# A change to a kernel

A Trainium2 kernel in raw Bass. Each change is traced through the code before it is run; then its result is given, and at the end why.

## The inputs

From the reference program:

~~~python
kernel_name = 'mk_seq_postln_d1_jaxref_r8_ddb7d6'
~~~

The reference program's inputs, by name, type and shape:

~~~text
L0_attn_x: float32 [2, 1024, 128]
L0_attn_norm_m_w: float32 [128]
L0_attn_in_proj_w: float32 [512, 128]
L0_attn_conv_w: float32 [256, 1, 4]
L0_attn_conv_b: float32 [256]
L0_attn_x_proj_w: float32 [33, 256]
L0_attn_dt_w: float32 [256, 1]
L0_attn_dt_b: float32 [256]
L0_attn_A_log: float32 [256, 16]
L0_attn_D_skip: float32 [256]
L0_attn_out_proj_w: float32 [128, 256]
L0_attn_norm_attn_w: float32 [128]
L0_attn_q_w: float32 [128, 128]
L0_attn_k_w: float32 [64, 128]
L0_attn_v_w: float32 [64, 128]
L0_attn_o_w: float32 [128, 128]
L0_attn_norm_ffn_w: float32 [128]
L0_attn_gate_w: float32 [341, 128]
L0_attn_up_w: float32 [341, 128]
L0_attn_down_w: float32 [128, 341]
L0_ffn_w1: float32 [128, 512]
L0_ffn_b1: float32 [512]
L0_ffn_w2: float32 [512, 128]
L0_ffn_b2: float32 [128]
~~~

## The kernel

This version passes the check below. Parts that the changes do not touch are left out, as marked.

~~~python
import concourse.bass as bass
from concourse import mybir
from contextlib import ExitStack
BATCH, SEQ, D = 2, 1024, 128
DI, NSTATE, DCONV = 256, 16, 4
HEADS, KV, HD = 4, 2, 32
FFN, MLP = 341, 512
CT = 512
NC = SEQ // CT
NH = DI // 128
NS, DS = 4, 32
NG, DG = NSTATE // NS, DI // DS
QT = SEQ // 128
FM = [128, 128, FFN - 256]
MM = MLP // 128
EPS_RMS, EPS_LN = 1e-6, 1e-5
W_COLS = {"in": 512, "xp": 2 * 33, "nm": 1, "na": 1, "nf": 1, "cb": 2, "dtw": 2, "dtb": 2, "dsk": 2,
          "b1": 4, "alog": 32, "out": 256, "q": 128, "k": 64, "v": 64, "o": 128, "gate": FFN,
          "up": FFN, "down": 384, "w1": 512, "w2": 512}
C_COLS = {"ident": 128, "center": 128, "mean": 128, "selD": 4 * 128, "sum": 32, "mask": 128, "ones": 128,
# ... lines 21 to 30 left out
SIGNALS = {
    "a_ready": 1, "nega_ready": 1, "square_ready": 8, "meansq_ready": 8, "log_ready": 8, "rstd_ready": 8, "xn_ready": 2,
# ... lines 33 to 45 left out
    "rden_ready": 2, "attn_stored": 2,
    "oproj_ready": 2, "h2_ready": 2, "xn3_ready": 2,
    "gateup_ready": 6, "gtanh_ready": 6, "gsilu_ready": 6, "swiglu_ready": 6,
    "down_ready": 2, "h3_ready": 2, "sum_ready": 2, "centered_ready": 2, "ln1_ready": 2, "ln1bias_ready": 2,
# ... lines 50 to 52 left out
def build(nc, x, wts, cst, convw, b2, out):
# ... lines 54 to 57 left out
    with ctx:
# ... lines 59 to 64 left out
        def W(name, a=0, b=None):
            at, n = W_AT[name]
            return w_sb[:, at + a:at + (n if b is None else b)]
        def C(name):
            at, n = C_AT[name]
            return c_sb[:, at:at + n]
# ... lines 71 to 79 left out
        wgate_sb = sb("wgate_sb", [128, FFN])
        wup_sb = sb("wup_sb", [128, FFN])
        wdown_sb = sb("wdown_sb", [128, 3, D])
# ... lines 83 to 89 left out
        x_sb = sb("x_sb", [128, SEQ])
        rstd_sb = sb("rstd_sb", [128, NC, CT])
        xn_sb = sb("xn_sb", [128, DCONV - 1 + SEQ])
        xs_sb = sb("xs_sb", [128, NC, NH, CT])
        zs_sb = sb("zs_sb", [128, NC, NH, CT])
        bc_sb = sb("bc_sb", [128, NC, CT], bf16)
        selbc_sb = sb("selbc_sb", [128, 32, 32], bf16)
        dt_sb = sb("dt_sb", [128, NC, NH, CT])
        e_sb = sb("e_sb", [128, NC, NH, CT])
        l_sb = sb("l_sb", [128, NC, NH, CT])
        delta_sb = sb("delta_sb", [128, NC, NH, CT])
        du_sb = sb("du_sb", [128, NC, NH, CT])
        brep_sb = sb("brep_sb", [128, NC, NG, CT])
        crep_sb = sb("crep_sb", [128, NC, NG, CT])
# ... lines 104 to 110 left out
        v_sb, th_sb = drive_sb, state_sb[:, 0:4, :]
# ... lines 112 to 116 left out
        h1_sb = zs_sb[:, 0, :, :].rearrange("p a t -> p (a t)")
        xn2_sb = e_sb[:, 0, :, :].rearrange("p a t -> p (a t)")
        attn_sb = l_sb[:, 1, :, :].rearrange("p a t -> p (a t)")
# ... lines 120 to 122 left out
        rest_sb = drive_sb[:, :, :].rearrange("p (c w) t -> p c w t", c=NC)
# ... lines 124 to 132 left out
        negmax_sb = sb("negmax_sb", [128, QT * HEADS])
        maxpart_sb = sb("maxpart_sb", [128, NC, 16, 2], bf16)
        rden_sb = rstd_sb
        h2_sb = du_sb[:, 0, :, :].rearrange("p a t -> p (a t)")
        swi_sb = brep_sb[:, :, 0:3, :]
        s_sb = delta_sb[:, 0, :, :]
        ln1_sb = delta_sb[:, 1, :, :]
        gelu_sb = crep_sb
        stats_sb = sb("stats_sb", [128, QT, 6])
        mv_sb = sb("mv_sb", [128, QT, 2])
        lv_sb = sb("lv_sb", [128, QT])
        spare_sb = sb("spare_sb", [128, 1])
        rs2_sb = sb("rs2_sb", [128, QT])
        ps = ctx.enter_context(nc.psum_tensor("ps", [128, 8 * CT], fp32))
        def bank(k, a=0, b=CT, rows=slice(0, 128)):
            return ps[rows, k * CT + a:k * CT + b]
        DU_BANK = [2, 6]
        XPROJ_BANK = [4, 6]
        B_BANK, C_BANK = [2, 0, 6, 6], [4, 4, 6, 6]
# ... lines 152 to 159 stand in the diff
        x_loaded = sem("x_loaded")
        out_free = sem("out_free")
        setup_dve = sem("setup_dve")
        setup_pool = sem("setup_pool")
        S = {name: sem(name) for name in SIGNALS}
        def twice(tile):
            return tile.rearrange("p (w t) -> p w t", w=1).to_broadcast([128, 2, CT])
        def turns(b):
            return lambda name, k: b * SIGNALS[name] + k
        def stack_target(u):
            c, m, pair = stack_unit(u)
            at = slice(c * CT, (c + 1) * CT)
            return kstack[0:96, m, :, at] if pair == 0 else qstack[0:96, m, 2 * pair - 2:2 * pair, at]
        block = ctx.enter_context(nc.Block())
        N_SETUP_DVE = 3
        @block.sync
        def _(sp):
            sp.dma_start(x_sb[:, :], x[:, 0:SEQ]).then_inc(x_loaded, 16)
            sp.dma_start(c_sb[:, :], cst).then_inc(consts_loaded, 16)
# ... lines 179 to 183 left out
            for b in range(BATCH):
                n = (b + 1) % BATCH
                sp.wait_ge(S["sum_ready"], NC * (b + 1))
                sp.dma_start(x_sb[:, :], x[:, n * SEQ:(n + 1) * SEQ]).then_inc(x_loaded, 16)
# ... lines 188 to 191 left out
        def _(pool):
# ... lines 193 to 196 left out
            nc.gpsimd.tensor_scalar(wbc_sb[:, :, :, :],
                                    W("xp").rearrange("p (h n) -> p h n", h=NH)[:, :, 0:32]
                                    .rearrange("p h (a n) -> p h a n", a=1).to_broadcast([128, NH, 3, 32]),
                                    0.5, 1.0, ALU.mult, ALU.mult)
            for h in range(NH):
                nc.gpsimd.tensor_scalar(wdt_sb[:, h, :], W("xp", 33 * h + 32, 33 * h + 33).to_broadcast([128, 128]),
                                        0.5, 1.0, ALU.mult, ALU.mult)
            nc.gpsimd.tensor_scalar(dskh_sb[:, :], W("dsk"), 0.5, 1.0, ALU.mult, ALU.mult)
            pool.wait_ge(consts_loaded, 16)
            for n, scale in ((0, 0.5), (1, 1.0)):
                last = nc.gpsimd.tensor_scalar(selbc_sb[:, 16 * n:16 * n + 16, :],
                                               C("sum")[:, 16 * n:16 * n + 16].rearrange("p (n a) -> p n a", a=1)
                                               .to_broadcast([128, 16, 32]), scale, 1.0, ALU.mult, ALU.mult)
            last.then_inc(setup_pool, 1)
            pool.wait_ge(rest_loaded, 16)
            pool.wait_ge(consts_loaded, 16)
            nc.gpsimd.tensor_scalar(wout_sb[:, :, :].rearrange("p h n -> p (h n)"), W("out"), 0.5, 1.0, ALU.mult,
                                    ALU.mult)
            nc.gpsimd.tensor_scalar(wq_sb[:, :], W("q"), W("na"), float(HD) ** -0.5, ALU.mult, ALU.mult)
            nc.gpsimd.tensor_scalar(wk_sb[:, :, :].rearrange("p (k r) d -> p k r d", k=KV),
                                    W("k").rearrange("p (k a d) -> p k a d", k=KV, a=1)
                                    .to_broadcast([128, KV, HEADS // KV, HD]), W("na"), 1.0, ALU.mult, ALU.mult)
            nc.gpsimd.tensor_scalar(wv_sb[:, :], W("v"), W("na"), 1.0, ALU.mult, ALU.mult)
            nc.gpsimd.tensor_scalar(wgate_sb[:, :], W("gate"), W("nf"), 1.0, ALU.mult, ALU.mult)
            nc.gpsimd.tensor_scalar(wup_sb[:, :], W("up"), W("nf"), 1.0, ALU.mult, ALU.mult)
            nc.gpsimd.tensor_scalar(wdown_sb[:, :, :].rearrange("p h n -> p (h n)"), W("down"), 0.5, 1.0, ALU.mult,
                                    ALU.mult)
            nc.gpsimd.tensor_copy(identb[:, :], C("ident"))
            nc.gpsimd.tensor_copy(maskb[:, :], C("mask")).then_inc(setup_pool, 1)
            with pool.Fori(0, BATCH) as b:
                count = turns(b)
                pool.wait_ge(S["delta_ready"], count("delta_ready", 2))
                nc.gpsimd.tensor_tensor(du_sb[:, 1, :, :], delta_sb[:, 1, :, :], xs_sb[:, 1, :, :],
                                        ALU.mult).then_inc(S["du1_ready"], 1)
                for k in range(32):
# ... lines 232 to 240 left out
                    nc.gpsimd.tensor_tensor(hc_sb[:, slot:slot + 2, :], state_sb[:, st:st + 2, :],
                                            twice(crep_sb[:, c, ng, :]), ALU.mult).then_inc(S["hc_ready"], 1)
                for c in range(NC):
                    at = slice(c * CT, (c + 1) * CT)
# ... lines 245 to 247 left out
                for c in range(NC):
                    pool.wait_ge(S["ln1_ready"], count("ln1_ready", c + 1))
                    nc.gpsimd.tensor_tensor(s_sb[:, c, :], ln1_sb[:, c, :], b2_sb[:, :].to_broadcast([128, CT]),
                                            ALU.add).then_inc(S["ln1bias_ready"], 1)
        @block.scalar
        def _(act):
            act.wait_ge(setup_pool, 1)
            def squares(src, k):
                nc.scalar.activation(sq_sb[:, k % 2, :], src, ACT.Square).then_inc(S["square_ready"], 1)
            def rstd(count, k, eps):
                act.wait_ge(S["meansq_ready"], count("meansq_ready", k + 1))
                nc.scalar.activation(log_sb[:, k % 2, :], bank(MEANSQ[k]), ACT.Ln,
                                     bias=eps_sb[:, eps:eps + 1]).then_inc(S["log_ready"], 1)
                act.wait_ge(S["log_ready"], count("log_ready", k + 1))
                nc.scalar.activation(rstd_sb[:, k % 2, :], log_sb[:, k % 2, :], ACT.Exp,
                                     scale=-0.5).then_inc(S["rstd_ready"], 1)
            def first_squares(x_loads, k):
                act.wait_ge(x_loaded, x_loads)
                for c in range(NC):
                    squares(x_sb[:, c * CT:(c + 1) * CT], k + c)
            act.preload_act_table_set(LN_EXP)
            first_squares(16, 0)
            for c in range(NC):
                rstd(turns(0), c, 0)
            with act.Fori(0, BATCH) as b:
                count = turns(b)
                act.wait_ge(loaded, 32)
                nc.scalar.activation(a_sb[:, :], W("alog"), ACT.Exp).then_inc(S["a_ready"], 1)
                act.preload_act_table_set("exp_and_others")
                act.wait_ge(setup_dve, N_SETUP_DVE)
                def tanh_x(u):
                    act.wait_ge(S["inproj_ready"], count("inproj_ready", u + 1))
                    half = u % 2
                    nc.scalar.activation(v_sb[:, u, :], bank(IN_BANK[u]), ACT.Identity, bias=W("cb", half, half + 1))
                    nc.scalar.activation(th_sb[:, u, :], bank(IN_BANK[u]), ACT.Tanh, scale=0.5,
                                         bias=cbh_sb[:, half:half + 1]).then_inc(S["tanh_ready"], 1)
                def tanh_z(u):
                    act.wait_ge(S["inproj_ready"], count("inproj_ready", u + 1))
                    nc.scalar.activation(zs_sb[:, u // 2 - 2, u % 2, :], bank(IN_BANK[u]), ACT.Tanh,
                                         scale=0.5).then_inc(S["tanh_ready"], 1)
                def bc_part1(c):
                    act.wait_ge(S["bcraw_ready"], count("bcraw_ready", c + 1))
                    nc.scalar.activation(bc1_sb[0:96, c, :], bank(XPROJ_BANK[c], rows=slice(0, 96)),
# ... lines 291 to 302 left out
                def log1p(c):
                    act.wait_ge(S["expabs_ready"], count("expabs_ready", c + 1))
                    nc.scalar.activation(l_sb[:, c, :, :], e_sb[:, c, :, :], ACT.Ln,
                                         bias=C("ones")[:, 0:1]).then_inc(S["log1p_ready"], 1)
# ... lines 307 to 362 left out
                def store_stack(u):
                    act.wait_ge(S["stack_ready"], count("stack_ready", u + 1))
                    nc.scalar.activation(stack_target(u), banks(4 + 2 * (u % 2), 2, rows=slice(0, 96)),
                                         ACT.Copy).then_inc(S["stack_a_stored"], 1)
                act.wait_ge(S["h1_ready"], count("h1_ready", 1))
                squares(h1_sb[:, 0:CT], 2)
                rstd(count, 2, 0)
# ... lines 370 to 372 left out
                squares(h1_sb[:, CT:], 3)
                store_stack(0)
                rstd(count, 3, 0)
# ... lines 376 to 381 left out
                def max_rows(c):
                    act.wait_ge(S["scores_ready"], count("scores_ready", 19 + 15 * c))
                    nc.scalar.activation(qstack[96:98, 0, 0:2, c * CT:(c + 1) * CT],
                                         banks(ROW_BANK[c], 2, rows=slice(96, 98)), ACT.Copy).then_inc(S["maxrow_a_stored"], 1)
                def exponential(v):
                    c, j, h, q0 = st_unit(v)
                    act.wait_ge(S["scorest_ready"], count("scorest_ready", v + 1))
                    if v >= 8:
                        act.wait_ge(S["pv_ready"], count("pv_ready", v // 4 - 1))
                    if v >= 24:
                        act.wait_ge(S["probsum_ready"], count("probsum_ready", v // 4 - 5))
                    nc.scalar.activation(pt_sb[:, v // 4 % 2, h, q0:CT], bank(st_bank(v), q0, CT),
                                         ACT.Exp).then_inc(S["probs_ready"], 1)
                def inverse_sum(c):
                    if c == 0:
                        act.wait_ge(S["pv_ready"], count("pv_ready", 4))
                    else:
                        act.wait_ge(S["den_ready"], count("den_ready", 1))
                    nc.scalar.activation(log_sb[:, c, :], bank(7), ACT.Ln).then_inc(S["logden_ready"], 1)
                    act.wait_ge(S["logden_ready"], count("logden_ready", c + 1))
                    nc.scalar.activation(rden_sb[:, c, :], log_sb[:, c, :], ACT.Exp,
                                         scale=-1.0).then_inc(S["rden_ready"], 1)
                max_rows(0)
                for v in range(16):
# ... lines 406 to 430 stand in the diff
                    m = u % MM
# ... lines 432 to 438 stand in the diff
                    rstd(count, 8 + c, 0)
                act.wait_ge(S["meanvar_ready"], count("meanvar_ready", 8))
                nc.scalar.activation(lv_sb[:, :], mv_sb[:, :, 1], ACT.Ln,
                                     bias=eps_sb[:, 1:2]).then_inc(S["logvar_ready"], 1)
                act.wait_ge(S["logvar_ready"], count("logvar_ready", 1))
                nc.scalar.activation(rs2_sb[:, :], lv_sb[:, :], ACT.Exp,
                                     scale=-0.5).then_inc(S["rstd2_ready"], 1)
        @block.vector
        def _(dve):
            nc.vector.memset(kstack[96:98, 0, :, :], 1.0)
            dve.wait_ge(loaded, 32)
            nc.vector.tensor_scalar(win_sb[:, :], W("in"), W("nm"), None, ALU.mult).then_inc(setup_dve, 1)
            nc.vector.tensor_scalar(cbh_sb[:, :], W("cb"), 0.5, None, ALU.mult).then_inc(setup_dve, 1)
            dve.wait_ge(setup_dve, 2)
            for j in range(DCONV):
                last = nc.vector.tensor_tensor(wconv_sb[:, j, :], win_sb[:, 0:DI], convw_sb[:, j, :], ALU.mult)
            last.then_inc(setup_dve, 1)
            assert N_SETUP_DVE == 3
            def first_norm(count, x_loads, k):
                dve.wait_ge(x_loaded, x_loads)
                for c in range(NC):
                    dve.wait_ge(S["rstd_ready"], count("rstd_ready", k + c + 1))
                    nc.vector.tensor_tensor(xn_sb[:, DCONV - 1 + c * CT:DCONV - 1 + (c + 1) * CT],
                                            x_sb[:, c * CT:(c + 1) * CT], rstd_sb[:, c, :],
                                            ALU.mult).then_inc(S["xn_ready"], 1)
            first_norm(turns(0), 16, 0)
            with dve.Fori(0, BATCH) as b:
                count = turns(b)
                dve.wait_ge(setup_pool, 2)
                def gate_x(u):
                    dve.wait_ge(S["tanh_ready"], count("tanh_ready", u + 1))
                    nc.vector.scalar_tensor_tensor(out=xs_sb[:, u // 2, u % 2, :], in0=th_sb[:, u, :], scalar=1.0,
                                                   in1=v_sb[:, u, :], op0=ALU.add,
                                                   op1=ALU.mult).then_inc(S["gated_ready"], 1)
                def gate_z(u):
                    dve.wait_ge(S["tanh_ready"], count("tanh_ready", u + 1))
                    zs = zs_sb[:, u // 2 - 2, u % 2, :]
                    nc.vector.scalar_tensor_tensor(out=zs, in0=zs, scalar=1.0, in1=bank(IN_BANK[u]), op0=ALU.add,
                                                   op1=ALU.mult).then_inc(S["gated_ready"], 1)
                def dt(c):
                    dve.wait_ge(S["dtraw_ready"], count("dtraw_ready", c + 1))
                    for h in range(NH):
                        nc.vector.tensor_scalar(dt_sb[:, c, h, :], bank(XPROJ_BANK[c] + 1), W("dtw", h, h + 1),
                                                W("dtb", h, h + 1), ALU.mult, ALU.add).then_inc(S["dtpre_ready"], 1)
                def bc_rest(c):
                    dve.wait_ge(S["bc1_ready"], count("bc1_ready", c + 1))
                    nc.vector.scalar_tensor_tensor(out=bcrest_sb[0:96, c, :], in0=bc1_sb[0:96, c, :],
                                                   scalar=C("less1")[0:96, :],
                                                   in1=bank(XPROJ_BANK[c], rows=slice(0, 96)), op0=ALU.mult,
                                                   op1=ALU.add).then_inc(S["bcrest_ready"], 1)
                def bc_parts(c):
                    dve.wait_ge(S["bc2_ready"], count("bc2_ready", c + 1))
                    nc.vector.scalar_tensor_tensor(out=bc_sb[0:96, c, :], in0=bc2_sb[0:96, c, :],
                                                   scalar=C("less2")[0:96, :], in1=bcrest_sb[0:96, c, :],
                                                   op0=ALU.mult, op1=ALU.add).then_inc(S["bcparts_ready"], 1)
# ... lines 494 to 497 left out
                def round_u(c):
                    dve.wait_ge(S["expabs_ready"], count("expabs_ready", c + 1))
                    nc.vector.tensor_scalar(u_sb[:, c, :, :], e_sb[:, c, :, :], 1.0, None,
                                            ALU.add).then_inc(S["u_ready"], 1)
                def residue(c):
                    dve.wait_ge(S["u_ready"], count("u_ready", c + 1))
                    nc.vector.scalar_tensor_tensor(out=u_sb[:, c, :, :], in0=u_sb[:, c, :, :], scalar=-1.0,
                                                   in1=e_sb[:, c, :, :], op0=ALU.add,
                                                   op1=ALU.subtract).then_inc(S["resid_ready"], 1)
                def relu_log(c):
                    dve.wait_ge(S["log1p_ready"], count("log1p_ready", c + 1))
                    nc.vector.scalar_tensor_tensor(out=delta_sb[:, c, :, :], in0=dt_sb[:, c, :, :], scalar=0.0,
                                                   in1=l_sb[:, c, :, :], op0=ALU.max,
                                                   op1=ALU.add).then_inc(S["relulog_ready"], 1)
# ... lines 512 to 516 left out
                nc.vector.tensor_scalar(nega_sb[:, :], a_sb[:, :], -1.0, None, ALU.mult).then_inc(S["nega_ready"], 1)
# ... lines 518 to 530 left out
                nc.vector.tensor_tensor(du_sb[:, 0, :, :], delta_sb[:, 0, :, :], xs_sb[:, 0, :, :],
                                        ALU.mult).then_inc(S["du0_ready"], 1)
# ... lines 533 to 538 left out
                def drive(k):
# ... lines 540 to 547 left out
                    nc.vector.tensor_tensor(drive_sb[:, slot:slot + 2, :], banks(DU_BANK[k // 4 % 2], 2),
                                            twice(brep_sb[:, c, ng, :]), ALU.mult).then_inc(S["drive_ready"], 1)
                def finish_y(k):
                    h, c = k // NC, k % NC
                    dve.wait_ge(S["hc_summed"], count("hc_summed", 32 * h + 8 * c + 24))
                    nc.vector.scalar_tensor_tensor(out=y_sb[:, c, h, :], in0=xs_sb[:, c, h, :],
                                                   scalar=dskh_sb[:, h:h + 1], in1=bank(4 + c), op0=ALU.mult,
                                                   op1=ALU.add).then_inc(S["yskip_ready"], 1)
                    dve.wait_ge(S["yskip_ready"], count("yskip_ready", k + 1))
                    nc.vector.tensor_tensor(y_sb[:, c, h, :], y_sb[:, c, h, :], zs_sb[:, c, h, :],
                                            ALU.mult).then_inc(S["y_ready"], 1)
                def add_mamba(c):
                    dve.wait_ge(S["outproj_ready"], count("outproj_ready", c + 1))
                    nc.vector.tensor_tensor(h1_sb[:, c * CT:(c + 1) * CT], x_sb[:, c * CT:(c + 1) * CT], bank(2 + c),
                                            ALU.add).then_inc(S["h1_ready"], 1)
                drive(0)
                for i in range(64):
# ... lines 565 to 576 left out
                    nc.vector.tensor_tensor_scan(state_sb[:, i % NST, :], decay_sb[:, i % NDEC, :],
                                                 drive_sb[:, i % NDRV, :], first,
                                                 ALU.mult, ALU.add).then_inc(S["state_ready"], 1)
# ... lines 580 to 589 left out
                def attention_norm(c):
                    dve.wait_ge(S["rstd_ready"], count("rstd_ready", 2 + c + 1))
                    nc.vector.tensor_tensor(xn2_sb[:, c * CT:(c + 1) * CT], h1_sb[:, c * CT:(c + 1) * CT],
                                            rstd_sb[:, c, :], ALU.mult).then_inc(S["xn2_ready"], 1)
# ... lines 594 to 598 left out
                def store_stack(u):
                    dve.wait_ge(S["stack_ready"], count("stack_ready", u + 1))
                    nc.vector.tensor_copy(stack_target(u), banks(4 + 2 * (u % 2), 2, rows=slice(0, 96))
# ... lines 602 to 615 left out
                def max_rows(c):
                    dve.wait_ge(S["scores_ready"], count("scores_ready", 19 + 15 * c))
                    nc.vector.tensor_copy(qstack[96:98, 0, 2:4, c * CT:(c + 1) * CT],
                                          banks(ROW_BANK[c] + 2, 2, rows=slice(96, 98))
                                          ).then_inc(S["maxrow_b_stored"], 1)
                def weighted_values(c):
                    dve.wait_ge(S["rden_ready"], count("rden_ready", c + 1))
                    nc.vector.tensor_tensor(attn_sb[:, c * CT:(c + 1) * CT], rden_sb[:, c, :], bank(6),
                                            ALU.mult).then_inc(S["attn_stored"], 1)
                for n in range(QT * HEADS):
                    K = (n // HEADS + 1) * 128
                    dve.wait_ge(S["scores_ready"], count("scores_ready", n + n // 18 + 1))
                    nc.vector.tensor_reduce(negmax_sb[:, n:n + 1], ps[:, scores_bank(n) * CT:scores_bank(n) * CT + K], AX.X,
                                            ALU.max, negate=True).then_inc(S["max_ready"], 1)
                    if n in (4, 7):
                        store_stack(n)
                    if n == 3:
                        rest(1)
                    if n == 14:
                        dve.wait_ge(S["v_ready"], count("v_ready", 1))
                        nc.vector.tensor_copy(vt_sb[:, :, :].rearrange("p a n -> p (a n)"),
                                              bank(4)).then_inc(S["v_stored"], 1)
                    if n % 16 == 15:
                        max_parts(n // 16)
# ... lines 640 to 645 stand in the diff
                    probs = pt_sb[:, g % 2, :, q0:CT]
                    dve.wait_ge(S["probs_ready"], count("probs_ready", 4 * g + 4))
                    if g == 4:
                        nc.vector.tensor_copy(probsum_sb[:, :, :], probs).then_inc(S["probsum_ready"], 1)
                    else:
# ... lines 651 to 685 stand in the diff
                    nc.vector.bn_stats(stats_sb[:, t, :], bank(6 + t // 4, (t % 4) * 128, (t % 4) * 128 + 128)
                                       ).then_inc(S["stats_ready"], 1)
                dve.wait_ge(S["stats_ready"], count("stats_ready", QT))
                nc.vector.memset(spare_sb[:, :], 0.0)
                for t in range(QT):
                    nc.vector.bn_aggr(mv_sb[:, t, :], stats_sb[:, t, :]).then_inc(S["meanvar_ready"], 1)
                first_norm(count, 16 * b + 32, 8)
                dve.wait_ge(S["rstd2_ready"], count("rstd2_ready", 1))
                dve.wait_ge(S["meanvar_ready"], count("meanvar_ready", 8))
                dve.wait_ge(out_free, 16 * b + 16)
                for t in range(QT):
                    last = nc.vector.tensor_scalar(out_sb[:, t, :],
                                                   bank(6 + t // 4, (t % 4) * 128, (t % 4) * 128 + 128),
                                                   mv_sb[:, t, 0:1], rs2_sb[:, t:t + 1], ALU.subtract, ALU.mult)
                last.then_inc(S["out_ready"], 1)
        @block.tensor
        def _(pe):
            mm = nc.tensor.matmul
            def meansq(count, k):
                pe.wait_ge(S["square_ready"], count("square_ready", k + 1))
                mm(bank(MEANSQ[k]), C("mean"), sq_sb[:, k % 2, :], start=True,
                   stop=True).then_inc(S["meansq_ready"], 1)
            pe.wait_ge(consts_loaded, 16)
            for c in range(NC):
                meansq(turns(0), c)
            with pe.Fori(0, BATCH) as b:
                count = turns(b)
# ... lines 713 to 719 stand in the diff
                        pe.wait_ge(S["crep0_stored"], count("crep0_stored", 2))
                    if u > 5:
                        pe.wait_ge(S["gated_ready"], count("gated_ready", u))
                    if u < 4:
                        for j in range(DCONV):
                            last = mm(bank(IN_BANK[u]), wconv_sb[:, j, half * 128:(half + 1) * 128],
                                      xn_sb[:, c * CT + j:c * CT + j + CT], start=(j == 0), stop=(j == DCONV - 1))
                    else:
                        last = mm(bank(IN_BANK[u]), win_sb[:, DI + half * 128:DI + (half + 1) * 128],
                                  xn_sb[:, DCONV - 1 + c * CT:DCONV - 1 + (c + 1) * CT], start=True, stop=True)
                    last.then_inc(S["inproj_ready"], 1)
                def x_proj_dt(c):
                    pe.wait_ge(S["gated_ready"], count("gated_ready", 2 * c + 2))
                    for h in range(NH):
                        last = mm(bank(XPROJ_BANK[c] + 1), wdt_sb[:, h, :], xs_sb[:, c, h, :], start=(h == 0),
                                  stop=(h == NH - 1))
                    last.then_inc(S["dtraw_ready"], 1)
                def x_proj_bc(c):
                    for h in range(NH):
                        last = mm(bank(XPROJ_BANK[c], rows=slice(0, 96)),
                                  wbc_sb[:, h, :, :].rearrange("p a n -> p (a n)"), xs_sb[:, c, h, :],
                                  start=(h == 0), stop=(h == NH - 1))
                    last.then_inc(S["bcraw_ready"], 1)
                def spread_b(k):
# ... lines 744 to 750 left out
                    for w in range(2):
                        n = 4 * (2 * (k % 2) + w)
                        last = mm(bank(B_BANK[k] + w), selbc_sb[0:96, n:n + 4, :].rearrange("p n r -> p (n r)"),
                                  bc_sb[0:96, c, :], start=True, stop=True)
                    last.then_inc(S["brep_ready"], 1)
                def spread_c(k):
# ... lines 757 to 763 left out
                    for w in range(2):
                        n = 16 + 4 * (2 * (k % 2) + w)
                        last = mm(bank(C_BANK[k] + w), selbc_sb[0:96, n:n + 4, :].rearrange("p n r -> p (n r)"),
                                  bc_sb[0:96, c, :], start=True, stop=True)
                    last.then_inc(S["crep_ready"], 1)
# ... lines 769 to 780 left out
                def spread(q, k, src, ready):
                    pr, c, _, _ = scan_tile(8 * q)
                    for s in range(2):
                        h, j = (2 * pr + s) // 4, (2 * pr + s) % 4
                        last = mm(bank(k + s), C("selD")[:, 128 * j:128 * j + 128], src[:, c, h, :], start=True,
                                  stop=True)
                    last.then_inc(S[ready], 1)
                def out_proj(c):
# ... lines 789 to 791 left out
                    pe.wait_ge(S["y_ready"], count("y_ready", NC + c + 1))
                    for h in range(NH):
                        last = mm(bank(2 + c), wout_sb[:, h, :], y_sb[:, c, h, :], start=(h == 0), stop=(h == NH - 1))
                    last.then_inc(S["outproj_ready"], 1)
                def qk(c):
# ... lines 797 to 799 left out
                    xn2 = xn2_sb[:, c * CT:(c + 1) * CT]
                    mm(bank(2 * c), wq_sb[:, :], xn2, start=True, stop=True)
                    mm(bank(2 * c + 1), wk_sb[:, :, :].rearrange("p a n -> p (a n)"), xn2, start=True,
                       stop=True).then_inc(S["qk_ready"], 1)
                def values():
                    pe.wait_ge(S["stack_a_stored"], count("stack_a_stored", 8))
                    for t in range(QT):
                        last = mm(bank(4, 64 * t, 64 * t + 64), xn2_sb[:, t * 128:(t + 1) * 128], wv_sb[:, :],
                                  start=True, stop=True)
                    last.then_inc(S["v_ready"], 1)
# ... lines 810 to 824 left out
                for i in range(64):
# ... lines 826 to 838 left out
                    if i == 60:
                        meansq(count, 2)
# ... lines 841 to 851 left out
                    mm(bank(4 + c, rows=slice(32 * j, 32 * j + 32)), C("sum"), hc_sb[:, i % NHC, :],
# ... lines 853 to 855 left out
                def scores(n):
# ... lines 857 to 861 left out
                    if n == 6:
                        pe.wait_ge(S["rest1_ready"], count("rest1_ready", NC))
# ... lines 864 to 872 left out
                    for k0 in range(0, K, CT):
                        k1 = min(k0 + CT, K)
                        mm(bank(scores_bank(n) + k0 // CT, 0, k1 - k0), qstack[0:96, 0, h, i * 128:(i + 1) * 128],
                           kstack[0:96, 0, h // 2, k0:k1], start=True, stop=(k1 < K))
                    mm(bank(scores_bank(n) + k0 // CT, k1 - k0 - 128, k1 - k0), identb[:, :], maskb[:, :],
                       start=False, stop=True).then_inc(S["scores_ready"], 1)
                def max_rows(c):
# ... lines 880 to 883 left out
                    for h in range(HEADS):
                        for i in range(4):
                            last = mm(bank(ROW_BANK[c] + h, i * 128, (i + 1) * 128, rows=slice(96, 98)),
                                      maxpart_sb[:, c, i * HEADS + h, :], identb[:, :], start=True, stop=True)
                    last.then_inc(S["scores_ready"], 1)
                def scores_t(v):
# ... lines 890 to 903 left out
                    at = slice(c * CT + q0, (c + 1) * CT)
                    mm(o, kstack[0:98, 0, h // 2, j * 128:(j + 1) * 128], qstack[0:98, 0, h, at], start=True,
                       stop=False)
                    last = mm(o, kstack[0:96, 1, h // 2, j * 128:(j + 1) * 128], qstack[0:96, 1, h, at], start=False,
                              stop=(j < 4 * c))
                    if j >= 4 * c:
                        last = mm(bank(st_bank(v), q0, q0 + 128), maskb[:, :], identb[:, :], start=False, stop=True)
                    last.then_inc(S["scorest_ready"], 1)
                def weighted(g):
                    c, j, _, q0 = st_unit(4 * g)
                    pe.wait_ge(S["probs_ready"], count("probs_ready", 4 * g + 4))
                    if g == 4:
                        pe.wait_ge(S["attn_stored"], count("attn_stored", 1))
                    for k in (6, 7) if c == 0 else (6,):
                        for h in range(HEADS):
                            kv = h // (HEADS // KV)
                            last = mm(bank(k, q0, CT, rows=slice(32 * h, 32 * h + 32)),
                                      vt_sb[:, j, kv * HD:(kv + 1) * HD] if k == 6 else C("ones")[:, 0:32],
                                      pt_sb[:, g % 2, h, q0:CT], start=(j == 0), stop=(j == 4 * c + 3))
                    last.then_inc(S["pv_ready"], 1)
                def stack(u):
                    c, m, pair = stack_unit(u)
                    which, parts = (1, K_PARTS) if pair == 0 else (0, Q_PARTS)
                    pe.wait_ge(S["part3_ready" if m else "part2_ready"], count("part3_ready" if m else "part2_ready", c + 1))
                    if u >= 2:
                        pe.wait_ge(S[stack_reader(u - 2)], count(stack_reader(u - 2), stack_reads(u - 2)))
                    for e in range(2):
                        row = 64 * e if pair == 0 else 64 * (pair - 1) + 32 * e
                        rows = slice(row, row + 32)
                        for g, n in enumerate(parts[m]):
# ... lines 934 to 939 stand in the diff
                qk(1)
                for n in range(18):
                    scores(n)
                    if 3 <= n < 12:
                        stack(n)
                    if n == 12:
                        values()
                max_rows(0)
                for v in range(16):
                    scores_t(v)
                    if v + 18 < 32:
                        scores(v + 18)
                    if v % 4 == 3 and v > 3:
                        weighted(v // 4 - 1)
                max_rows(1)
                weighted(3)
                for g in range(4, 12):
                    for v in range(4 * g, 4 * g + 4):
# ... lines 958 to 1004 stand in the diff
                for c in range(NC):
                    pe.wait_ge(S["gelu_ready"], count("gelu_ready", MM * (c + 1)))
                    pe.wait_ge(S["ln1bias_ready"], count("ln1bias_ready", c + 1))
                    for t in range(4):
                        o = bank(6 + c, t * 128, (t + 1) * 128)
                        for m in range(MM):
                            mm(o, gelu_sb[:, c, m, t * 128:(t + 1) * 128], W("w2", m * 128, (m + 1) * 128),
                               start=(m == 0), stop=False)
                        last = mm(o, s_sb[:, c, t * 128:(t + 1) * 128], C("ident"), start=False, stop=True)
                    last.then_inc(S["mlpout_ready"], 1)
def scan_tile(i):
    return i // 16, (i // 8) % 2, (i // 2) % 4, i % 2
def stack_unit(u):
    return u // 6, u // 3 % 2, u % 3
def stack_reader(u):
    return "stack_b_stored" if u in (1, 4, 7) else "stack_a_stored"
def stack_reads(u):
    return sum(stack_reader(v) == stack_reader(u) for v in range(u + 1))
# ... lines 1023 to 1031 left out
def kernel(**inputs):
# ... lines 1033 to 1038 left out
    down = np.zeros((384, D), np.float32)
    down[:FFN] = f["attn_down_w"].T
    alog = f["attn_A_log"].reshape(DG, DS, NG, NS).transpose(3, 1, 0, 2).reshape(128, DG * NG)
    parts = {
        "in": f["attn_in_proj_w"].T, "xp": halves(f["attn_x_proj_w"].T, 2), "out": halves(f["attn_out_proj_w"].T, 2),
        "q": f["attn_q_w"].T, "k": f["attn_k_w"].T, "v": f["attn_v_w"].T, "o": f["attn_o_w"].T,
        "gate": f["attn_gate_w"].T, "up": f["attn_up_w"].T, "down": halves(down, 3),
        "w1": f["ffn_w1"], "w2": halves(f["ffn_w2"], 4),
# ... lines 1047 to 1054 left out
    consts = {
        "ident": eye, "center": eye - np.float32(1 / 128), "mean": np.full((128, 128), 1 / 128, np.float32),
# ... lines 1057 to 1073 left out
~~~

## The check

Each version is built for the chip and then run in the instruction-level simulator with its race detector on. The run must end, and the outputs must be finite and agree with the reference within bounds. A version can fail by a data race, a semaphore race, a deadlock, NaN or inf, wrong values, a read of memory that it has not written, or a refusal by the build. The simulator fills memory that was never written with NaN and refuses most reads of bytes that still belong to an earlier tile.

## Change 1, to the kernel above

~~~diff
--- before.py
+++ after.py
@@ -152,8 +152,9 @@
         IN_BANK = [0, 1, 2, 3, 2, 5, 5, 5]
         def banks(k, n, rows=slice(0, 128)):
             return ps[rows, k * CT:(k + n) * CT].rearrange("p (w t) -> p w t", w=n)
+        OPROJ_BANK = [7, 6]
         ROW_BANK = [4, 0]
-        MEANSQ = [4, 5, 4, 2, 6, 7, 6, 7, 4, 5]
+        MEANSQ = [4, 5, 4, 2, 7, 7, 6, 7, 0, 1]
         loaded = sem("loaded")
         rest_loaded = sem("rest_loaded")
         consts_loaded = sem("consts_loaded")
@@ -406,25 +407,30 @@
                     exponential(v)
                 max_rows(1)
                 inverse_sum(0)
+                def swiglu_squares(c):
+                    act.wait_ge(S["h2_ready"], count("h2_ready", c + 1))
+                    squares(h2_sb[:, c * CT:(c + 1) * CT], 4 + c)
                 for v in range(16, 48):
                     exponential(v)
+                    if v == 27:
+                        swiglu_squares(0)
+                    if v == 35:
+                        rstd(count, 4, 0)
                 inverse_sum(1)
-                for c in range(NC):
-                    act.wait_ge(S["h2_ready"], count("h2_ready", c + 1))
-                    squares(h2_sb[:, c * CT:(c + 1) * CT], 4 + c)
-                    rstd(count, 4 + c, 0)
+                swiglu_squares(1)
+                rstd(count, 5, 0)
                 act.preload_act_table_set("exp_and_others")
                 for u in range(6):
                     rows = slice(0, FM[u % 3])
                     act.wait_ge(S["gateup_ready"], count("gateup_ready", u + 1))
                     if u >= 4:
                         act.wait_ge(S["gsilu_ready"], count("gsilu_ready", u - 3))
-                    nc.scalar.activation(th_sb[rows, u % 4, :], bank(2 * (u % 2), rows=rows), ACT.Tanh,
+                    nc.scalar.activation(th_sb[rows, u % 4, :], bank(2 * (u % 3), rows=rows), ACT.Tanh,
                                          scale=0.5).then_inc(S["gtanh_ready"], 1)
                 act.preload_act_table_set(LN_EXP)
                 for c in range(NC):
                     act.wait_ge(S["centered_ready"], count("centered_ready", c + 1))
-                    squares(bank(4 + c), 6 + c)
+                    squares(bank(c), 6 + c)
                 for c in range(NC):
                     rstd(count, 6 + c, 1)
                 for u in range(8):
@@ -432,7 +438,7 @@
                     if u == 4:
                         first_squares(16 * b + 32, 8)
                     act.wait_ge(S["mlp_ready"], count("mlp_ready", u + 1))
-                    nc.scalar.activation(gelu_sb[:, u // MM, m, :], bank(u % 4), ACT.Gelu,
+                    nc.scalar.activation(gelu_sb[:, u // MM, m, :], bank(2 + u % 4), ACT.Gelu,
                                          bias=W("b1", m, m + 1)).then_inc(S["gelu_ready"], 1)
                 act.preload_act_table_set(LN_EXP)
                 for c in range(NC):
@@ -640,6 +646,31 @@
                     if n == 16:
                         max_rows(0)
                 max_rows(1)
+                def add_attention(c):
+                    dve.wait_ge(S["oproj_ready"], count("oproj_ready", c + 1))
+                    nc.vector.tensor_tensor(h2_sb[:, c * CT:(c + 1) * CT], h1_sb[:, c * CT:(c + 1) * CT],
+                                            bank(OPROJ_BANK[c]), ALU.add).then_inc(S["h2_ready"], 1)
+                def swiglu_norm(c):
+                    dve.wait_ge(S["rstd_ready"], count("rstd_ready", 4 + c + 1))
+                    nc.vector.tensor_tensor(xn2_sb[:, c * CT:(c + 1) * CT], h2_sb[:, c * CT:(c + 1) * CT],
+                                            rstd_sb[:, c, :], ALU.mult).then_inc(S["xn3_ready"], 1)
+                def swiglu(u):
+                    c, m = u // 3, u % 3
+                    rows = slice(0, FM[m])
+                    dve.wait_ge(S["gtanh_ready"], count("gtanh_ready", u + 1))
+                    nc.vector.scalar_tensor_tensor(out=v_sb[rows, u % 4, :], in0=th_sb[rows, u % 4, :], scalar=1.0,
+                                                   in1=bank(2 * (u % 3), rows=rows), op0=ALU.add,
+                                                   op1=ALU.mult).then_inc(S["gsilu_ready"], 1)
+                    dve.wait_ge(S["gsilu_ready"], count("gsilu_ready", u + 1))
+                    nc.vector.tensor_tensor(swi_sb[rows, c, m, :], v_sb[rows, u % 4, :],
+                                            bank(2 * (u % 3) + 1, rows=rows), ALU.mult).then_inc(S["swiglu_ready"], 1)
+                def add_residuals(c):
+                    dve.wait_ge(S["down_ready"], count("down_ready", c + 1))
+                    nc.vector.tensor_tensor(s_sb[:, c, :], h2_sb[:, c * CT:(c + 1) * CT], bank(6 + c),
+                                            ALU.add).then_inc(S["h3_ready"], 1)
+                    dve.wait_ge(S["h3_ready"], count("h3_ready", c + 1))
+                    nc.vector.tensor_tensor(s_sb[:, c, :], s_sb[:, c, :], x_sb[:, c * CT:(c + 1) * CT],
+                                            ALU.add).then_inc(S["sum_ready"], 1)
                 weighted_values(0)
                 for g in range(4, 12):
                     _, _, _, q0 = st_unit(4 * g)
@@ -651,35 +682,21 @@
                         dve.wait_ge(S["probsum_ready"], count("probsum_ready", g - 4))
                         nc.vector.tensor_tensor(probsum_sb[:, :, q0:CT], probsum_sb[:, :, q0:CT], probs,
                                                 ALU.add).then_inc(S["probsum_ready"], 1)
+                    if g == 5:
+                        add_attention(0)
+                    if g == 9:
+                        swiglu_norm(0)
                 weighted_values(1)
-                for c in range(NC):
-                    dve.wait_ge(S["oproj_ready"], count("oproj_ready", c + 1))
-                    nc.vector.tensor_tensor(h2_sb[:, c * CT:(c + 1) * CT], h1_sb[:, c * CT:(c + 1) * CT], bank(c),
-                                            ALU.add).then_inc(S["h2_ready"], 1)
-                for c in range(NC):
-                    dve.wait_ge(S["rstd_ready"], count("rstd_ready", 4 + c + 1))
-                    nc.vector.tensor_tensor(xn2_sb[:, c * CT:(c + 1) * CT], h2_sb[:, c * CT:(c + 1) * CT],
-                                            rstd_sb[:, c, :], ALU.mult).then_inc(S["xn3_ready"], 1)
+                add_attention(1)
+                swiglu_norm(1)
                 for u in range(6):
-                    c, m = u // 3, u % 3
-                    rows = slice(0, FM[m])
-                    dve.wait_ge(S["gtanh_ready"], count("gtanh_ready", u + 1))
-                    nc.vector.scalar_tensor_tensor(out=v_sb[rows, u % 4, :], in0=th_sb[rows, u % 4, :], scalar=1.0,
-                                                   in1=bank(2 * (u % 2), rows=rows), op0=ALU.add,
-                                                   op1=ALU.mult).then_inc(S["gsilu_ready"], 1)
-                    dve.wait_ge(S["gsilu_ready"], count("gsilu_ready", u + 1))
-                    nc.vector.tensor_tensor(swi_sb[rows, c, m, :], v_sb[rows, u % 4, :],
-                                            bank(2 * (u % 2) + 1, rows=rows), ALU.mult).then_inc(S["swiglu_ready"], 1)
-                for c in range(NC):
-                    dve.wait_ge(S["down_ready"], count("down_ready", c + 1))
-                    nc.vector.tensor_tensor(s_sb[:, c, :], h2_sb[:, c * CT:(c + 1) * CT], bank(6 + c),
-                                            ALU.add).then_inc(S["h3_ready"], 1)
-                    dve.wait_ge(S["h3_ready"], count("h3_ready", c + 1))
-                    nc.vector.tensor_tensor(s_sb[:, c, :], s_sb[:, c, :], x_sb[:, c * CT:(c + 1) * CT],
-                                            ALU.add).then_inc(S["sum_ready"], 1)
+                    if u == 5:
+                        add_residuals(0)
+                    swiglu(u)
+                add_residuals(1)
                 for c in range(NC):
                     dve.wait_ge(S["rstd_ready"], count("rstd_ready", 6 + c + 1))
-                    nc.vector.tensor_tensor(ln1_sb[:, c, :], rstd_sb[:, c, :], bank(4 + c),
+                    nc.vector.tensor_tensor(ln1_sb[:, c, :], rstd_sb[:, c, :], bank(c),
                                             ALU.mult).then_inc(S["ln1_ready"], 1)
                 for t in range(QT):
                     dve.wait_ge(S["mlpout_ready"], count("mlpout_ready", t // 4 + 1))
@@ -713,7 +730,7 @@
                 pe.wait_ge(setup_dve, N_SETUP_DVE)
                 def in_proj(u):
                     c, half = u // 2 % 2, u % 2
-                    pe.wait_ge(S["xn_ready"], count("xn_ready", c + 1))
+                    pe.wait_ge(S["xn_ready"], count("xn_ready", 2 if u else 1))
                     if u == 4:
                         pe.wait_ge(S["tanh_ready"], count("tanh_ready", 3))
                     if u == 5:
@@ -934,6 +951,30 @@
                             last = mm(bank(4 + 2 * (u % 2) + e, rows=slice(32 * g, 32 * g + 32)), identb[:, rows],
                                       part_sb[n][:, which, c * CT:(c + 1) * CT], start=True, stop=True)
                     last.then_inc(S["stack_ready"], 1)
+                def o_proj(c):
+                    pe.wait_ge(S["attn_stored"], count("attn_stored", c + 1))
+                    mm(bank(OPROJ_BANK[c]), W("o"), attn_sb[:, c * CT:(c + 1) * CT], start=True,
+                       stop=True).then_inc(S["oproj_ready"], 1)
+                def gate_up(u):
+                    c, m = u // 3, u % 3
+                    rows = slice(0, FM[m])
+                    pe.wait_ge(S["xn3_ready"], count("xn3_ready", c + 1))
+                    if u >= 3:
+                        pe.wait_ge(S["swiglu_ready"], count("swiglu_ready", u - 2))
+                    xn3 = xn2_sb[:, c * CT:(c + 1) * CT]
+                    mm(bank(2 * (u % 3), rows=rows), wgate_sb[:, m * 128:m * 128 + FM[m]], xn3, start=True, stop=True)
+                    mm(bank(2 * (u % 3) + 1, rows=rows), wup_sb[:, m * 128:m * 128 + FM[m]], xn3, start=True,
+                       stop=True).then_inc(S["gateup_ready"], 1)
+                def down(c):
+                    for m in range(3):
+                        pe.wait_ge(S["swiglu_ready"], count("swiglu_ready", 3 * c + m + 1))
+                        last = mm(bank(6 + c), wdown_sb[0:FM[m], m, :], swi_sb[0:FM[m], c, m, :], start=(m == 0),
+                                  stop=(m == 2))
+                    last.then_inc(S["down_ready"], 1)
+                def center(c):
+                    pe.wait_ge(S["sum_ready"], count("sum_ready", c + 1))
+                    mm(bank(c), C("center"), s_sb[:, c, :], start=True,
+                       stop=True).then_inc(S["centered_ready"], 1)
                 for u in range(3):
                     stack(u)
                 meansq(count, 3)
@@ -958,47 +999,36 @@
                         scores_t(v)
                     if g > 4:
                         weighted(g - 1)
+                    if g == 5:
+                        o_proj(0)
+                    if g == 7:
+                        meansq(count, 4)
                 weighted(11)
                 pe.wait_ge(S["probsum_ready"], count("probsum_ready", 8))
+                pe.wait_ge(S["xn3_ready"], count("xn3_ready", 1))
                 for h in range(HEADS):
                     last = mm(bank(7, rows=slice(32 * h, 32 * h + 32)), C("ones")[:, 0:32], probsum_sb[:, h, :],
                               start=True, stop=True)
                 last.then_inc(S["den_ready"], 1)
-                for c in range(NC):
-                    pe.wait_ge(S["attn_stored"], count("attn_stored", c + 1))
-                    mm(bank(c), W("o"), attn_sb[:, c * CT:(c + 1) * CT], start=True,
-                       stop=True).then_inc(S["oproj_ready"], 1)
-                for c in range(NC):
-                    meansq(count, 4 + c)
-                for u in range(6):
-                    c, m = u // 3, u % 3
-                    rows = slice(0, FM[m])
-                    pe.wait_ge(S["xn3_ready"], count("xn3_ready", c + 1))
-                    pe.wait_ge(S["h2_ready"], count("h2_ready", 2))
-                    if u >= 2:
-                        pe.wait_ge(S["swiglu_ready"], count("swiglu_ready", u - 1))
-                    xn3 = xn2_sb[:, c * CT:(c + 1) * CT]
-                    mm(bank(2 * (u % 2), rows=rows), wgate_sb[:, m * 128:m * 128 + FM[m]], xn3, start=True, stop=True)
-                    mm(bank(2 * (u % 2) + 1, rows=rows), wup_sb[:, m * 128:m * 128 + FM[m]], xn3, start=True,
-                       stop=True).then_inc(S["gateup_ready"], 1)
-                for c in range(NC):
-                    for m in range(3):
-                        pe.wait_ge(S["swiglu_ready"], count("swiglu_ready", 3 * c + m + 1))
-                        last = mm(bank(6 + c), wdown_sb[0:FM[m], m, :], swi_sb[0:FM[m], c, m, :], start=(m == 0),
-                                  stop=(m == 2))
-                    last.then_inc(S["down_ready"], 1)
-                for c in range(NC):
-                    pe.wait_ge(S["sum_ready"], count("sum_ready", c + 1))
-                    mm(bank(4 + c), C("center"), s_sb[:, c, :], start=True,
-                       stop=True).then_inc(S["centered_ready"], 1)
-                for c in range(NC):
-                    meansq(count, 6 + c)
+                gate_up(0)
+                o_proj(1)
+                gate_up(1)
+                meansq(count, 5)
+                for u in range(2, 5):
+                    gate_up(u)
+                down(0)
+                gate_up(5)
+                center(0)
+                down(1)
+                meansq(count, 6)
+                center(1)
+                meansq(count, 7)
                 for u in range(8):
                     c, m = u // MM, u % MM
                     pe.wait_ge(S["ln1_ready"], count("ln1_ready", c + 1))
                     if u >= 4:
                         pe.wait_ge(S["gelu_ready"], count("gelu_ready", u - 3))
-                    mm(bank(u % 4), W("w1", m * 128, (m + 1) * 128), ln1_sb[:, c, :], start=True,
+                    mm(bank(2 + u % 4), W("w1", m * 128, (m + 1) * 128), ln1_sb[:, c, :], start=True,
                        stop=True).then_inc(S["mlp_ready"], 1)
                 for c in range(NC):
                     meansq(count, 8 + c)
~~~

### Trace

1. The hunks in order.
 - `OPROJ_BANK = [7, 6]` is new. `MEANSQ[4]` goes 6→7 and `MEANSQ[8:10]` goes 4,5→0,1.
 - ACT: `swiglu_squares(0)` moves after v=27 and `rstd(count, 4, 0)` after v=35. The tanh bank becomes `2*(u%3)`, the centre banks 0,1 and the gelu banks 2 to 5.
 - DVE: helpers are defined. `add_attention(0)` moves to g=5, `swiglu_norm(0)` to g=9, and `add_residuals(0)` before `swiglu(5)`.
 - PE `in_proj` waits for xn_ready 2 when u>0.
 - PE: `o_proj(0)` moves to g=5 and `meansq(count, 4)` to g=7. The denominator gains a wait on xn3. The tail is interleaved, the h2_ready 2 wait goes, and the w1 products use banks 2 to 5.

2. Bank 7, first half. For c=0, `weighted` fills banks 6 and 7; for c=1 only bank 6 (`for k in (6, 7) if c == 0 else (6,)`). Can `o_proj(0)` overwrite the denominator that `inverse_sum(0)` reads? It waits for attn_stored 1. That follows rden_ready 1, which follows the Ln of `bank(7)` through logden_ready. The write comes after the read.

3. Bank 7 onward. `meansq(4)` waits for square_ready 5. That comes from `swiglu_squares(0)` after h2_ready 1, so `add_attention(0)` has read bank 7. The denominator products then need `rstd(4)` to have read bank 7. The new line `pe.wait_ge(S["xn3_ready"], count("xn3_ready", 1))` supplies this: xn3_ready 1 follows rstd_ready 5, which follows the Ln. `meansq(5)` waits for square_ready 6, behind h2_ready 2, oproj_ready 2, attn_stored 2, rden_ready 2 and the Ln of the second denominator. `down(1)` overwrites bank 7 after `gate_up(3)` waited for xn3_ready 2, hence after `rstd(5)`. `meansq(7)` needs `add_residuals(1)` done with bank 7; square_ready 8 follows centered_ready 2, sum_ready 2 and h3_ready 2. Every handover is ordered.

4. Bank 6. `o_proj(1)` waits for attn_stored 2, incremented by the instruction that reads `bank(6)`. `down(0)` must follow `add_attention(1)`'s read; `meansq(5)` before it already waited for square_ready 6, behind h2_ready 2. `meansq(6)` waits for square_ready 7, behind centered_ready 1, sum_ready 1 and h3_ready 1, so `add_residuals(0)` has read bank 6. The closing MLP products into banks 6 and 7 follow ln1_ready 2, behind the Ln reads of `rstd(6)` and `rstd(7)`.

5. Banks 0 to 5 in the gate products. With u%3, u=0,1,2 use pairs 0-1, 2-3, 4-5. Can these still hold scores unread by an exponential? `weighted(11)` waits for probs_ready 4*11+4=48, all exponentials, whatever `st_bank` returns. For u=3,4,5 the wait is swiglu_ready 1,2,3, the previous user of the same pair, and that tick also follows its tanh and first DVE read. Dropping h2_ready 2 loses nothing, since banks 0 and 1 no longer hold the output projection.

6. Centre and w1. `center(0)` writes bank 0, last read by the first instruction of `swiglu(3)`. DVE itself waits for gsilu_ready 4 afterwards, then issues `add_residuals(0)` at u=5, so sum_ready 1 is later. `center(1)` writes bank 1, read by `swiglu(3)`'s second instruction (swiglu_ready 4); `down(1)` has waited for swiglu_ready 6. The first four w1 products, in banks 2 to 5, also follow swiglu_ready 6, and u=4 to 7 wait for gelu_ready 1 to 4. The gelu reads use the same `2 + u % 4`.

7. `meansq(8)` and `meansq(9)` write banks 0 and 1. The centred values there are read by `squares` (square_ready 8 waited) and by ln1 (ln1_ready 2 waited at u=4). Next turn, does `in_proj(0)` overwrite bank 0 before `rstd(8)`? Its wait is 2b+1: xn_ready 3 on b=1, following rstd(8). `in_proj(1)` writes bank 1 and now waits for 2b+2, following rstd(9). The old wait for u=1 would have been 2b+1, so this edit is what protects bank 1. `in_proj(2)` and `(3)` write banks 2 and 3 after the MLP's gelu_ready 8 wait. On the first turn the initial pair, banks 4 and 5, is covered by xn_ready 2.

8. Small SBUF slots. `rden_sb = rstd_sb`, so `rstd(4)` overwrites slot 0 with rden for c=0 still there? `weighted_values(0)` has read it, as attn_stored 1 precedes oproj, h2, square and meansq. `inverse_sum(1)` writes slot 1, leaving slot 0 for `swiglu_norm(0)`. `rstd(5)` rewrites slot 1 after attn_stored 2, and `rstd(6)` rewrites slot 0 after xn3_ready 1. sq_sb alternates: squares(5) takes slot 1, squares(6) takes slot 0 once meansq(4) finished, squares(7) takes slot 1 after `rstd(5)` on ACT waited for meansq_ready 6. log_sb follows the same parity, and each Ln to Exp has its own wait.

9. Large tiles now written earlier. `xn2_sb` chunk 0 is overwritten at g=9; its readers `qk` and `values` finished, since DVE waited for v_ready at n=14. `h1_sb` survives to `add_attention(1)` in the printed code. `h2_sb` lies in du_sb[:, 0], written at g=5 while pt_sb and probsum_sb are live. The lines that place pt_sb, probsum_sb and the stacks are left out, so an overlap cannot be excluded; no printed line shows one. `th_sb` and `v_sb` writes still come after `rstd(5)` and the denominator products, so after all attention readers on PE.

10. Deadlock through attention. ACT stops after v=27 for h2_ready 1. DVE at g=5 needs probs_ready 24, already met, and oproj_ready 1; PE issues `o_proj(0)` after scores_t(23) and weighted(4), needing probs_ready 20 and attn_stored 1. ACT's v=24..27 need pv_ready 5 and probsum_ready 1, both available. PE `meansq(4)` at g=7 needs weighted(6), probs_ready 28, met by v=27, then square_ready 5. ACT v=28..35 need at most pv_ready 7 and probsum_ready 3; weighted(6) precedes `meansq(4)`. `rstd(4)` then finds meansq_ready 5. DVE's wait at g=9 comes after its probsum tick 6, the count v=44 needs. No cycle among the printed waits.

11. Tail. PE den → ACT inverse_sum(1) → attn_stored 2 → o_proj(1) → h2 2 → squares(5) → meansq(5) → xn3 2 → gate_up(3). `add_residuals(0)` precedes `swiglu(5)` on DVE and needs down_ready 1, that is swiglu_ready 3, which is earlier. `gate_up(5)` needs only xn3_ready 2 and swiglu_ready 3. `center(0)` needs sum_ready 1, and `down(1)` needs swiglu 6, after gate_up(5). `meansq(6)` before `center(1)` needs only squares(6). This drains. Signal totals per turn are unchanged: oproj 2, h2 2, gateup 6, down 2, square and rstd 8 each.

12. Legality. PSUM is written by PE and read by ACT and DVE only; the Trainium skill's PSUM page keeps an output within one bank, and every product here is at most 512 columns. Each DVE instruction has at most one PSUM input. Its warning about two engines on one bank and quadrant is met by the orderings in steps 2 to 7. The early Square, Ln and Exp calls fall before the switch to `exp_and_others`, beside the existing Ln and Exp of `inverse_sum`.

13. No fault is found. The riskiest access is the denominator's write to bank 7 after `meansq(4)`, closed by the xn3_ready 1 wait; next is `in_proj(1)` on bank 1, closed by the widened xn_ready wait. The residual doubt is the unprinted aliasing of step 9. A pass is forecast.

Verdict before the run: it passes the check (chance of passing: 87 in 100).

### Result

The version passed the check.

## Why change 1 passed

A near version failed with a data race:

~~~text
PsumBankConflict: PSUM bank conflict (core 0): PE WRITE(ps) and the earlier Activation READ(ps) both use PSUM bank 1, partitions 0-31, and nothing orders them: the earlier instruction is Activation instruction #203 and engine PE is only synchronized with Activation instructions through #202.
Prior Instruction I-1080 : ACT Activation wait:S[meansq_ready]>=R[Activation_tmp_1077] out=[dt.float32@log_sb_set+512:[[1024, 128], [1, 512]]] in=[dt.float32@ps_set+512:[[4096, 128], [1, 512]], dt.float32@eps_sb_set:[[2, 128], [1, 1]], 1, 0] func=ActivationFunctionType.Ln  update:S[log_ready]++1
[cut]
~~~

From that version to this one:

~~~diff
--- before.py
+++ after.py
@@ -731,5 +731,5 @@
                 def in_proj(u):
                     c, half = u // 2 % 2, u % 2
-                    pe.wait_ge(S["xn_ready"], count("xn_ready", c + 1))
+                    pe.wait_ge(S["xn_ready"], count("xn_ready", 2 if u else 1))
                     if u == 4:
                         pe.wait_ge(S["tanh_ready"], count("tanh_ready", 3))
~~~

The change moves the last two mean-square products with `MEANSQ = [4, 5, 4, 2, 7, 7, 6, 7, 0, 1]`, so `meansq(count, 9)` leaves its result in bank 1 for ACT's `rstd(count, 8 + c, 0)`. On the next turn `in_proj(1)` writes the same bank, since `IN_BANK` begins `[0, 1, ...`. This is where it could most easily break.

In the near version `in_proj(1)` waited for `count("xn_ready", c + 1)`. With u=1, c is 0, so on b=1 the value was 3. xn_ready 3 comes from the first chunk of `first_norm(count, 16 * b + 32, 8)`, after rstd_ready from `rstd(8)` only. The Ln of `rstd(9)` on bank 1 was not covered.

The message fits: a PE write against an ACT `Ln` that reads `ps_set+512` and writes `log_sb_set+512`, bank 1 and slot k % 2 = 1. ACT was known only through #202, the read was #203. The PE instruction is cut from the message, but the repair changes only the wait in `in_proj`, and u=1 is the only entry of `IN_BANK` in bank 1, so `in_proj(1)` is the writer.

`count("xn_ready", 2 if u else 1)` raises the wait to 4 for u=1, which follows `rstd(9)`. Bank 0 needs only 3. The deciding rule is the message's: two engines on one PSUM bank and the same partitions must be ordered; the PSUM page likewise asks for guarding by bank and quadrant.

On a chip. No chip run of this version is shown, and a pass in the simulator leaves that open.

The trace in hindsight. The forecast was right. Step 7 decided it: xn_ready 3 follows `rstd(8)`, xn_ready 4 follows `rstd(9)`, and the old wait for u=1 gave only 3; the near run confirms that bank 1 needed it. Step 13 ranked the denominator's write to bank 7 as riskiest and `in_proj(1)` only next; the near run shows the latter. Step 9 rested on left-out lines that place pt_sb, probsum_sb and the stacks; the pass finds no race there in the simulator. Step 5 used `st_bank` without its lines but did not depend on its values, because `weighted(11)` waits for 48 probabilities.

To carry over. When a PSUM result at the end of a loop body is moved to another bank, find the first writer of that bank in the next turn and check that its wait value counts the reader of that very chunk, not the chunk before.
